# A change to a kernel

A Trainium2 kernel in raw Bass. Each change is traced through the code before it is run; then its result is given, and at the end why.

## The inputs

From the reference program:

~~~python
kernel_name = 'mk_perceiver_d2_seqx_r4_f1c90a'
~~~

The reference program's inputs, by name, type and shape:

~~~text
x: float32 [8, 64, 512]
ctx_1024: float32 [8, 1601, 256]
mask_BxS2_bf1: bool [8, 1601]
L0_xattn_Wq: float32 [512, 512]
L0_xattn_bq: float32 [512]
L0_xattn_Wk: float32 [256, 512]
L0_xattn_bk: float32 [512]
L0_xattn_Wv: float32 [256, 512]
L0_xattn_bv: float32 [512]
L0_xattn_Wkv_dca: float32 [256, 1024]
L0_xattn_bkv_dca: float32 [1024]
L0_xattn_qn_w: float32 [32]
L0_xattn_qn_b: float32 [32]
L0_xattn_kn_w: float32 [32]
L0_xattn_kn_b: float32 [32]
L0_xattn_kn_dca_w: float32 [32]
L0_xattn_kn_dca_b: float32 [32]
L0_xattn_Wo: float32 [512, 512]
L0_xattn_bo: float32 [512]
L0_attn_W_Q: float32 [16, 128, 512]
L0_attn_W_K: float32 [16, 128, 512]
L0_attn_W_V: float32 [16, 128, 512]
L0_attn_W_O: float32 [16, 512, 128]
L0_ffn_gate_w: float32 [8, 512]
L0_ffn_w_up: float32 [1408, 512]
L0_ffn_w_gate: float32 [1408, 512]
L0_ffn_w_down: float32 [512, 1408]
L0_ffn_up_A: float32 [8, 16, 512]
L0_ffn_up_B: float32 [8, 1408, 16]
L0_ffn_gate_A: float32 [8, 16, 512]
L0_ffn_gate_B: float32 [8, 1408, 16]
L0_ffn_down_A: float32 [8, 16, 1408]
L0_ffn_down_B: float32 [8, 512, 16]
L1_xattn_Wq: float32 [512, 2048]
L1_xattn_Wk: float32 [256, 1024]
L1_xattn_Wv: float32 [256, 1024]
L1_xattn_Wo: float32 [2048, 512]
L1_attn_w_qkv: float32 [2560, 512]
L1_attn_w_o: float32 [512, 2048]
L1_ffn_w_up: float32 [1024, 512]
L1_ffn_w_down: float32 [512, 1024]
~~~

## The kernel

This version passes the check below. Parts that the changes do not touch are left out, as marked.

~~~python
from contextlib import ExitStack
import numpy as np
import concourse.bass as bass
import concourse.mybir as mybir
F32 = mybir.dt.float32
F32R = mybir.dt.float32r
BF16 = mybir.dt.bfloat16
U8 = mybir.dt.uint8
U32 = mybir.dt.uint32
ALU = mybir.AluOpType
ACT = mybir.ActivationFunctionType
AX = mybir.AxisListType
P = 128
B, S, D = 8, 64, 512
T = B * S // P
DC = D // P
KEYS, DKV = 1601, 256
CC = DKV // P
BANK = 512
FULL = KEYS // P
BIG = 1.0e30
# ... lines 22 to 32 left out
    def sb(self, name, shape, dt=F32):
        return self.stack.enter_context(self.nc.sbuf_tensor(f"{self.name}_{name}", shape, dt))
    def psum(self):
        return self.stack.enter_context(self.nc.psum_tensor(f"{self.name}_ps", [P, 8, BANK], F32))
    def sem(self, name):
        Stage.held.append(self.nc.alloc_semaphore(f"{self.name}_{name}"))
        return Stage.held[-1]
class Bank:
    def __init__(self, st, ps, index, uses):
        self.at, self.uses = ps[:, index, :], uses
# ... lines 43 to 73 left out
        self.sem, self.n = st.sem(name), 0
# ... lines 75 to 79 left out
    def __init__(self, st, c, ps, banks=(0, 1), transposed=True):
# ... lines 81 to 126 left out
def load_x(nc, c, x):
    with Stage(nc, "load") as st:
        loaded = st.sem("loaded")
        with nc.Block() as block:
            @block.sync
            def _(sp):
                sp.dma_start(c.X[:, :, :], x.rearrange("b s d -> (b s) d").rearrange("(t p) d -> p t d", p=P)
                             ).then_inc(loaded, 16)
                sp.dma_start(c.ident[:, :], c.tables["identity"]).then_inc(loaded, 16)
# ... lines 136 to 148 left out
class SmallSoftmax:
    def __init__(self, st, scale, mask, groups=T, keys=P):
        self.scale, self.mask, self.groups, self.keys = scale, mask, groups, keys
        self.logits = [st.sb(f"logits{i}", [P, groups, keys]) for i in range(2)]
        self.probs = [st.sb(f"probs{i}", [P, groups, keys]) for i in range(2)]
        self.rowmax = st.sb("rowmax", [P, 2, groups])
        self.rowsum = st.sb("rowsum", [P, 2, groups])
        self.scores_ready = st.sem("scores_ready")
        self.masked = st.sem("masked")
        self.max_done = st.sem("max_done")
        self.shifted = st.sem("shifted")
        self.exp_done = st.sem("exp_done")
        self.sum_done = st.sem("sum_done")
        self.inverse_done = st.sem("inverse_done")
        self.probs_ready = st.sem("probs_ready")
        self.probs_flipped = st.sem("probs_flipped")
    def vector_before_exp(self, v, bank, par, n, released=None):
        L = self.logits[par]
        v.wait_ge(self.scores_ready, n + 1)
        v.tensor_tensor(L[:, :, :], bank.rearrange("p (t k) -> p t k", t=self.groups), self.mask, ALU.add
                        ).then_inc(self.masked, 1)
        v.wait_ge(self.masked, n + 3)
        if released is not None:
            v.sem_inc(released, 1)
        v.tensor_reduce(self.rowmax[:, par, :], L[:, :, :], AX.X, ALU.max).then_inc(self.max_done, 1)
        v.wait_ge(self.max_done, n + 1)
        v.tensor_tensor(L[:, :, :], L[:, :, :], spread(self.rowmax[:, par, :], self.keys), ALU.subtract
                        ).then_inc(self.shifted, 1)
    def scalar_exp(self, act, par, n):
        act.wait_ge(self.shifted, n + 1)
        act.wait_ge(self.probs_flipped, n + 1)
        act.activation(self.probs[par][:, :, :], self.logits[par][:, :, :], ACT.Exp, scale=self.scale
                       ).then_inc(self.exp_done, 1)
    def vector_after_exp(self, v, par, n):
        R = self.probs[par]
        v.wait_ge(self.exp_done, n + 1)
        v.tensor_reduce(self.rowsum[:, par, :], R[:, :, :], AX.X, ALU.add).then_inc(self.sum_done, 1)
        v.wait_ge(self.sum_done, n + 1)
        v.reciprocal(self.rowsum[:, par, :], self.rowsum[:, par, :]).then_inc(self.inverse_done, 1)
        v.wait_ge(self.inverse_done, n + 1)
        v.tensor_tensor(R[:, :, :], R[:, :, :], spread(self.rowsum[:, par, :], self.keys), ALU.mult
                        ).then_inc(self.probs_ready, 1)
H0, HD0 = 16, 32
HG0 = H0 // 4
DCA = 16
# ... lines 194 to 213 left out
def cross_attention_0(nc, c, d):
    with Stage(nc, "x0") as st:
        ps = st.psum()
        qT = st.sb("qT", [P, HG0, B * S])
# ... lines 218 to 235 left out
def x0_queries_and_side_keys(nc, c, d, ps, qT, wkv, bk, kn, ctxT, load_context):
    with Stage(nc, "x0a") as st:
# ... lines 238 to 259 left out
        sm = SmallSoftmax(st, SCALE0, mask[:, :].unsqueeze(1).broadcast_to([P, 4 * T, 2 * DCA]), 4 * T, 2 * DCA)
# ... lines 261 to 286 left out
        with nc.Block() as block:
            @block.sync
            def _(sp):
                def load(sem, dst, src):
                    sp.dma_start(dst, src).then_inc(sem, 16)
# ... lines 292 to 301 left out
                for j in range(4):
                    rows = slice(32 * j, 32 * j + 32)
                    for tile, w, bias in ((qn, d["L0_xattn_qn_w"], d["L0_xattn_qn_b"]), (kn, d["L0_xattn_kn_w"], d["L0_xattn_kn_b"]),
                                          (sn, d["L0_xattn_kn_dca_w"], d["L0_xattn_kn_dca_b"])):
                        for i, a in enumerate((w, bias)):
                            sp.dma_start(tile[rows, i:i + 1], a.rearrange("(p a) -> p a", a=1)).then_inc(loaded_m, 16)
                sp.dma_start(mask[:, :], c.tables["side_mask"]).then_inc(loaded_mask, 16)
                load_context(sp, d["ctx_1024"][0])
            @block.gpsimd
            def _(g):
                ln.gpsimd(g)
                for j in range(4):
                    rows = slice(32 * j, 32 * j + 32)
# ... lines 315 to 335 left out
            def _(v):
# ... lines 337 to 359 left out
                def center_weight(s, k):
                    src = wraw[s][:, k, :] if k < CC else braw[:, D * s:D * s + D]
                    dst = (exact[:, k, s, 0, :].rearrange("p (h d) -> p h d", d=HD0) if k < CC
# ... lines 363 to 393 left out
            def _(pe):
                pe.sem_inc(sm.probs_flipped, 2)
                pe.sem_inc(sm.masked, 2)
# ... lines 397 to 438 left out
                def scores(g):
                    pe.wait_ge(sm.masked, g + 1)
# ... lines 441 to 443 left out
                    mm.then_inc(sm.scores_ready, 1)
                def flip(g):
                    pe.wait_ge(sm.probs_ready, g + 1)
# ... lines 447 to 452 left out
                    mm.then_inc(sm.probs_flipped, 1)
# ... lines 454 to 473 left out
            def _(act):
# ... lines 475 to 493 left out
                for j in range(4):
                    rows = slice(32 * j, 32 * j + 32)
                    act.activation(kside[rows, :, :, 32 * j:32 * j + 32],
                                   ps[rows, T % 2, :].rearrange("p (g t n) -> p g t n", g=HG0, t=T), ACT.Identity,
                                   scale=sn[rows, 0:1], bias=sn[rows, 1:2]).then_inc(scaled, 1)
                act.wait_ge(vs_ready, 1)
                for t in range(T):
                    for j in range(4):
                        rows = slice(32 * j, 32 * j + 32)
# ... lines 503 to 506 left out
                def tail(g):
                    act.wait_ge(sm.probs_flipped, g + 3)
# ... lines 509 to 522 left out
def x0_main_attention(nc, c, d, ps, qT, wkv, bk, kn, ctxT, y, load_context, y_loaded, load_output):
    with Stage(nc, "x0b") as st:
# ... lines 525 to 531 left out
        kT = st.sb("kT", [P, 2, KT * P])
        sq = [st.sb(f"sq{g}", [P, 4 * P]) for g in range(2)]
        vn = st.sb("vn", [P, KT, 2, 8 * HD0])
# ... lines 535 to 589 left out
        begun, scored, kept, max_done = st.sem("begun"), st.sem("scored"), st.sem("kept"), st.sem("max_done")
# ... lines 591 to 594 left out
        apart = st.sem("apart")
# ... lines 596 to 607 left out
        with nc.Block() as block:
# ... lines 609 to 615 left out
            def _(pe):
                def make(seq, e):
# ... lines 618 to 621 left out
                    if kind == "Y":
# ... lines 623 to 626 left out
                        pe.sem_inc(apart, 1)
# ... lines 628 to 650 left out
                    if kind == "T":
                        _, half, j = e
                        rows = 32 * chunks[j][1]
                        pe.wait_ge(w_kept, 8 * seq + (4 * half + j + 1))
                        pe.transpose(out[:, 0:rows], wsb[0:rows, :], c.ident[0:rows, 0:rows]).then_inc(w_turned, 1)
# ... lines 656 to 681 left out
                def scores(seq, n, g, r):
                    half, kt, i = n // KT, n % KT, 2 * g + r
                    rows = slice(64 * r, 64 * r + 64)
# ... lines 685 to 687 left out
                def step(part, seq, n):
                    if part == "first" and n == 0:
# ... lines 690 to 692 left out
                        mm.then_inc(begun, 1)
# ... lines 694 to 721 left out
                    if n < TILES:
# ... lines 723 to 725 left out
                        pe.wait_ge(begun, TILES * seq + n + 1)
# ... lines 727 to 732 left out
                        if after:
                            mm.then_inc(begun, 1)
# ... lines 735 to 746 left out
                    if t is not None:
# ... lines 748 to 754 left out
                        if kt == FULL:
                            pe.sem_inc(apart, 1)
                        for h in range(8):
                            g, rows = h // 4, slice(32 * (h % 4), 32 * (h % 4) + 32)
# ... lines 759 to 764 left out
            def _(g_):
                def deviations(seq, half, j):
                    t0, n = chunks[j]
                    whole = n - (t0 + n == KT)
                    g_.wait_ge(w_done, 8 * seq + (4 * half + j + 1))
                    g_.sem_inc(apart, 1)
# ... lines 771 to 776 left out
                def step(part, seq, n):
                    t = lagged(part, n, LAG_SUB)
                    if t is not None and t % KT and not (part == "last" and t >= LATE):
# ... lines 780 to 782 left out
                        if kt == 1:
                            g_.wait_ge(sum_flipped, 2 * seq + t // KT + 1)
                            old = ring[0:m, slot_of(seq, t - 1), :]
                        else:
                            g_.wait_ge(summed, (KT - 1) * (2 * seq + t // KT) + (kt - 1))
                        g_.wait_ge(exp_done, TILES * seq + (t + 1))
                        g_.sem_inc(apart, 1)
                        g_.tensor_tensor(total[half][0:m, :], old, src, ALU.add).then_inc(summed, 1)
# ... lines 791 to 793 left out
                steps(lambda e: deviations(0, e[1], e[2]) if e[0] == "T" else None, step)
            @block.vector
            def _(v):
                v.memset(qbd[:, :, :], 0.0).then_inc(zeroed, 1)
                v.memset(headsum[:, :], 0.0).then_inc(zeroed, 1)
                v.memset(kT[:, :, MAIN0:KT * P], 0.0).then_inc(zeroed, 1)
# ... lines 800 to 838 left out
                def step(part, seq, n):
# ... lines 840 to 897 left out
                    if f is not None:
# ... lines 899 to 901 left out
                        for j in range(4):
                            rows = slice(32 * j, 32 * j + 32)
# ... lines 904 to 908 left out
                        token = (seq if f >= 0 else seq - 1) * S
# ... lines 910 to 915 left out
            def _(act):
                def take(seq, e):
# ... lines 918 to 925 left out
                    if e[0] == "K":
# ... lines 927 to 930 left out
                        act.activation(kT[:, g, k0:k0 + n], src[:, 0:n], ACT.Identity, bias=bias).then_inc(k_done, 1)
# ... lines 932 to 935 left out
                    if e[0] == "W":
                        _, half, j = e
                        rows = 32 * chunks[j][1]
# ... lines 939 to 941 left out
                        act.activation(wsb[0:rows, :], src[0:rows, 0:P], ACT.Copy).then_inc(w_kept, 1)
# ... lines 943 to 956 left out
                for hp in range(2):
                    for bp in range(2):
                        src = ps[64 * bp:64 * bp + 64, M_BANK, 0:16 * T].rearrange("p (t k a) -> p t k a", t=T, a=2)
                        dst = qshift[64 * hp:64 * hp + 64, :].rearrange("p (t a k) -> p t a k", t=T, a=2)
# ... lines 961 to 963 left out
                def place_queries(seq, half):
                    for j in range(4):
                        rows = slice(32 * j, 32 * j + 32)
                        act.activation(qbd[rows, 2 * half:2 * half + 2, S * j:S * j + S],
                                       qT[rows, 2 * half:2 * half + 2, seq * S:seq * S + S], ACT.Identity,
                                       scale=kn[rows, 0:1]).then_inc(q_placed, 1)
# ... lines 970 to 1015 left out
HA, HDA = 16, 128
def self_attention_0(nc, c, d):
    with Stage(nc, "a0") as st:
# ... lines 1019 to 1023 left out
        wvT = [st.sb(f"wvT{u}", [P, DC * P]) for u in range(2)]
        woT = [split_pair(f"woT{u}", [P, D]) for u in range(2)]
        xT = split_pair("xT", [P, DC, B * S])
# ... lines 1027 to 1029 left out
        pT = [st.sb(f"pT{u}", [P, T * P]) for u in range(2)]
        causal = st.sb("causal", [P, P])
        ln = NormTranspose(st, c, ps)
        sm = SmallSoftmax(st, HDA ** -0.5, causal[:, :].unsqueeze(1).broadcast_to([P, T, P]))
# ... lines 1034 to 1081 left out
        with nc.Block() as block:
            @block.sync
            def _(sp):
# ... lines 1085 to 1090 left out
                for u in range(2):
                    load_qkv(u, slice(u, u + 1))
                    load_out(u, slice(u, u + 1))
                    if u == 0:
                        sp.dma_start(causal[:, :], c.tables["causal"]).then_inc(mask_loaded, 16)
# ... lines 1096 to 1105 left out
            def _(pe):
                pe.sem_inc(sm.probs_flipped, 2)
                pe.sem_inc(sm.masked, 2)
# ... lines 1109 to 1115 left out
                def body(part, i, first):
                    for off, op, k in plan(part):
# ... lines 1118 to 1143 left out
                        if op == "S":
# ... lines 1145 to 1150 left out
                            mm.then_inc(sm.scores_ready, 1)
                        if op == "F":
                            pe.wait_ge(sm.probs_ready, h + 1)
# ... lines 1154 to 1174 left out
            def _(act):
# ... lines 1176 to 1180 left out
                def body(part, i, first):
                    for off, op, k in plan(part):
# ... lines 1183 to 1189 left out
                        if op == "W" and k == 2:
                            act.activation(wvT[u][:, :], src, ACT.Copy).then_inc(done, 1)
# ... lines 1192 to 1200 left out
                        if op == "F":
                            act.sem_inc(sm.probs_flipped, 1)
                            act.activation(pT[u][:, :], src, ACT.Copy).then_inc(done, 1)
# ... lines 1204 to 1207 left out
            def _(v):
# ... lines 1209 to 1212 left out
                for t in range(T):
                    v.wait_ge(x_hi, t + 1)
                    rows = slice(t * P, (t + 1) * P)
                    split(v, xT[0][:, :, rows], xT[1][:, :, rows], c.xT[:, :, rows]).then_inc(x_done, 1)
# ... lines 1217 to 1255 left out
def ffn_routing(nc, c, d, ps, cb, mk, a0, ad, bdT):
    with Stage(nc, "fr") as st:
# ... lines 1258 to 1282 left out
        with nc.Block() as block:
            @block.sync
            def _(sp):
                for dst, src in ((gw[:, :], d["L0_ffn_gate_w"]), (pick[:, :, :], c.tables["pick"]), (expert[:, :], c.tables["expert"]),
                                 (an[0][:, :], d["L0_ffn_up_A"].rearrange("e r d -> (e r) d")),
                                 (an[1][:, :], d["L0_ffn_gate_A"].rearrange("e r d -> (e r) d"))):
                    sp.dma_start(dst, src).then_inc(loaded, 16)
# ... lines 1290 to 1390 left out
def ffn_hidden(nc, c, d, ps, cb, mk, a0, ad, bdT):
    with Stage(nc, "fh") as st:
# ... lines 1393 to 1401 left out
        xT = split_pair("xT", [P, DC, B * S])
# ... lines 1403 to 1421 left out
        apart = st.sem("apart")
# ... lines 1423 to 1464 left out
        with nc.Block() as block:
            @block.sync
            def _(sp):
                def load(u, m):
                    rows = bass.ds(m * P, P)
                    for k, w in enumerate((d["L0_ffn_w_up"], d["L0_ffn_w_gate"])):
                        sp.dma_start(wn[u][k][:, :], w[rows, :]).then_inc(loaded[u], 16)
                    sp.dma_start(adn[u][:, :], d["L0_ffn_down_A"][:, :, rows].rearrange("e r h -> (e r) h")).then_inc(loaded[u], 16)
                    for k, w in enumerate((d["L0_ffn_up_B"], d["L0_ffn_gate_B"])):
                        sp.dma_start(bn[u][k][:, :].rearrange("p (e r) -> p e r", e=E),
                                     w[:, rows, :].rearrange("e p r -> p e r")).then_inc(loaded[u], 16)
# ... lines 1476 to 1478 left out
                def reload(u, m):
                    sp.wait_ge(w_done, 3 * m - 3)
                    sp.sem_inc(apart, 1)
                    load(u, m)
                    sp.wait_ge(wd_done, m - 1)
                    sp.sem_inc(apart, 1)
# ... lines 1485 to 1493 left out
            def _(pe):
# ... lines 1495 to 1498 left out
                def body(part, i, first):
                    for off, op, k in plan(part):
                        u, h = (off + 1) % 2, first + off
                        nth = nth_of_parity(part, i, off)
                        if op in "WLD":
# ... lines 1504 to 1508 left out
                            pe.sem_inc(apart, 1)
# ... lines 1510 to 1546 left out
            def _(act):
                for sem in (silu_done, silu_done):
                    act.sem_inc(sem, 1)
                for j in range(DC):
                    act.activation(xT[0][:, j, :], c.xT[:, j, :], ACT.Copy).then_inc(x_hi, 1)
# ... lines 1552 to 1573 left out
            def _(g_):
                def body(part, i, first):
                    for off, op, k in plan(part):
                        u, h = (off + 1) % 2, first + off
                        if op == "G" and k == 1:
                            hi, lo = (a[:, bass.ds(h, 1), :].rearrange("p a n -> p (a n)") for a in mixed)
                            g_.wait_ge(both_done, h + 1)
                            g_.sem_inc(apart, 1)
                            g_.tensor_copy(hi, both[u][:, :]).then_inc(mixed_hi, 1)
                            g_.wait_ge(mixed_hi, h + 1)
                            g_.sem_inc(apart, 1)
                            split(g_, hi, lo, both[u][:, :]).then_inc(mixed_done, 1)
                steps(g_, body)
            @block.vector
            def _(v):
# ... lines 1589 to 1597 left out
                def body(part, i, first):
                    for off, op, k in plan(part):
# ... lines 1600 to 1614 left out
                        if op == "G":
# ... lines 1616 to 1620 left out
                            if k == 1:
                                v.wait_ge(ch_done, 2 * h + 2)
                                if part != "prologue":
                                    v.wait_ge(mixed_done, h)
                                    v.sem_inc(apart, 1)
# ... lines 1626 to 1661 left out
def x1_queries(nc, c, d, ps, qz, wkT, mask8, load_context, mask_loaded):
    with Stage(nc, "x1a") as st:
# ... lines 1664 to 1666 left out
        xT = [st.sb(f"xT{i}", [P, DC, B * S], F32R) for i in ("hi", "lo")]
# ... lines 1668 to 1674 left out
        with nc.Block() as block:
            @block.sync
            def _(sp):
# ... lines 1678 to 1684 left out
                for b in range(B):
                    keys = d["mask_BxS2_bf1"][b:b + 1, :]
                    sp.dma_start(mask8[KT * b:KT * b + FULL, :], keys[:, 0:FULL * P].rearrange("a (t p) -> (a t) p", p=P)
                                 ).then_inc(mask_loaded, 16)
                    sp.dma_start(mask8[KT * b + FULL:KT * b + KT, 0:TAIL1], keys[:, FULL * P:KEYS]).then_inc(mask_loaded, 16)
# ... lines 1690 to 1735 left out
            def _(v):
                ln.vector(v)
                for t in range(T):
                    rows = slice(t * P, (t + 1) * P)
                    v.wait_ge(x_hi, t + 1)
                    split(v, xT[0][:, :, rows], xT[1][:, :, rows], c.xT[:, :, rows]).then_inc(x_done, 1)
# ... lines 1742 to 1744 left out
def x1_attention(nc, c, d, ps, qz, wkT, y, mask8, load_context, y_loaded, mask_loaded):
    with Stage(nc, "x1b") as st:
# ... lines 1747 to 1755 left out
        py = st.sb("py", [P, CC, COLS])
# ... lines 1757 to 1797 left out
        apart = st.sem("apart")
# ... lines 1799 to 1807 left out
        with nc.Block() as block:
# ... lines 1809 to 1817 left out
            def _(pe):
                def make_piece(seq, kind, i, ch, number):
# ... lines 1820 to 1822 left out
                    if kind == "Y":
                        t0, n = QUADS1[i]
                        pe.wait_ge(y_loaded[i], 16 * seq + 16)
                        for t in range(n):
                            m = size(t0 + t)
                            mm = pe.transpose(out[:, t * P:t * P + m], y[0:m, t0 + t, ch * P:(ch + 1) * P],
                                              c.ident[0:m, 0:m])
# ... lines 1830 to 1837 left out
                pe.transpose(ps[:, X_BANK, 0:KT * B], mask_rows[0:KT * B, :], c.ident[0:KT * B, 0:KT * B]
# ... lines 1839 to 1842 left out
                def step(part, seq, par, n):
                    f = half_at(part, n, 14)
                    if f is not None:
                        pe.wait_ge(rowmax_done, 2 * seq + f + 1)
                        if not (part == "first" and f == 0):
                            pe.wait_ge(shifted, TILES * seq + KT * f)
                        for t in range(4):
                            mm = pe.transpose(ps[:, M_BANK, t * P:(t + 1) * P],
                                              rowmax[:, f % 2, t:t + 1].broadcast_to([P, P]), c.ident[:, :])
                        mm.then_inc(max_spread, 1)
                    f = half_at(part, n, 28)
                    if f is not None:
                        pe.wait_ge(summed, (KT - 1) * (2 * seq + f + 1))
                        pe.wait_ge(rowmax_done, 2 * B if part == "last" and f == 1 else 2 * seq + f + 2)
                        for t in range(4):
                            mm = pe.transpose(ps[:, X_BANK, t * P:(t + 1) * P], total[f % 2][:, t * P:(t + 1) * P], c.ident[:, :])
                        mm.then_inc(sum_flipped, 1)
                    f = half_at(part, n, 29)
                    if f is not None:
                        pe.wait_ge(rowsum_done, 3 * (2 * seq + f) + 3)
                        for t in range(4):
                            mm = pe.transpose(ps[:, X_BANK, t * P:(t + 1) * P],
                                              inverse[:, f % 2, t:t + 1].broadcast_to([P, P]), c.ident[:, :])
                        mm.then_inc(sum_spread, 1)
                    if n < TILES:
# ... lines 1868 to 1872 left out
                        if not (part == "first" and n < 2):
# ... lines 1874 to 1880 left out
                    if f is not None:
                        pe.wait_ge(max_done, (KT - 1) * (2 * seq + f + 1))
                        pe.wait_ge(out_done, 2 * seq + f + 1)
                        for t in range(4):
                            mm = pe.transpose(ps[:, X_BANK, t * P:(t + 1) * P], run[f % 2][:, t * P:(t + 1) * P], c.ident[:, :])
                        mm.then_inc(max_flipped, 1)
                    t = lagged(part, n, LAG_PV)
                    if t is not None:
# ... lines 1889 to 1893 left out
                        for ch in range(CC):
                            if kt == 0 and not (part == "first" and t == 0):
# ... lines 1896 to 1905 left out
                    if f is not None:
                        pe.wait_ge(normed, 2 * (2 * seq + f) + 2)
                        if part == "first":
# ... lines 1909 to 1917 left out
            def _(g_):
                def step(part, seq, par, n):
                    t = lagged(part, n, LAG_SUB)
                    if t is not None and t % KT:
# ... lines 1922 to 1924 left out
                        if kt == 1:
                            g_.wait_ge(sum_flipped, 2 * seq + t // KT + 1)
                            old = ring[0:m, key_slot(par, t - 1, LIFE), :]
                        else:
                            g_.wait_ge(summed, (KT - 1) * (2 * seq + t // KT) + (kt - 1))
                        g_.wait_ge(exp_done, TILES * seq + (t + 1))
                        g_.sem_inc(apart, 1)
                        g_.tensor_tensor(total[half][0:m, :], old, src, ALU.add).then_inc(summed, 1)
                    kt = n - SPLIT_FROM
                    if 0 <= kt < KT:
                        m = size(kt)
                        hi, lo = (a[0:m, kt, :] for a in yv)
                        g_.wait_ge(yv_hi, KT * seq + (kt + 1))
                        split(g_, hi, lo, y[0:m, kt, :]).then_inc(yv_done, 1)
                steps(g_, step)
# ... lines 1940 to 2007 left out
            def _(act):
# ... lines 2009 to 2016 left out
                set_keymask(slice(0, KT))
                for number, (kind, i, ch) in enumerate(AHEAD.values()):
                    high_piece(kind, i, ch, number)
                def step(part, seq, par, n):
                    f = half_at(part, n, 30)
                    if f is not None:
                        act.wait_ge(pv_done, TILES * seq + KT * f + KT)
                        if not (part == "first" and f == 0):
# ... lines 2025 to 2031 left out
                    if t is not None:
                        kt = t % KT
                        m = size(kt)
                        if not (part == "first" and t < 4):
# ... lines 2036 to 2065 left out
                    if 0 <= kt < KT:
                        m = size(kt)
                        if part == "first":
# ... lines 2069 to 2074 left out
                    if f is not None:
                        act.wait_ge(out_full, 2 * seq + f + 2)
                        heads = slice(8 * (f % 2), 8 * (f % 2) + 8)
# ... lines 2078 to 2128 left out
HR, KVR, HDR = 32, 4, 64
PAIRSR = HR // KVR // 2
def self_attention_1(nc, c, d, load_after, gpsimd_after, scalar_after):
    with Stage(nc, "a1") as st:
# ... lines 2133 to 2136 left out
        wkvn = [st.sb(f"wkvn{k}", [HDR, D]) for k in range(2)]
        wT = [split_pair(f"wT{u}", [P, DC * P]) for u in range(2)]
        woT = [split_pair(f"woT{u}", [P, D]) for u in range(2)]
        wkT = split_pair("wkT", [P, DC, 2, HDR])
        wvT = st.sb("wvT", [P, DC, HDR])
        xT = split_pair("xT", [P, DC, B * S])
# ... lines 2143 to 2145 left out
        straight = st.sb("straight", [P, B * S])
        crossed = st.sb("crossed", [P, B * S])
        cosine, sine = st.sb("cosine", [P, B * S]), st.sb("sine", [P, B * S])
        turn = st.sb("turn", [P, P])
# ... lines 2150 to 2159 stand in the diff
        x_hi, x_done = st.sem("x_hi"), st.sem("x_done")
        wT_hi, wT_done = st.sem("wT_hi"), st.sem("wT_done")
        wo_hi, wo_done = st.sem("wo_hi"), st.sem("wo_done")
        kv_hi, kv_done = st.sem("kv_hi"), st.sem("kv_done")
        z_hi, z_done = st.sem("z_hi"), st.sem("z_done")
        v_done = st.sem("v_done")
        plain_done = st.sem("plain_done")
        straight_done = st.sem("straight_done")
# ... lines 2168 to 2173 stand in the diff
            return [(off + {"W": 1, "Q": 1, "A": 1, "N": -1, "F": -1, "V": -1, "O": -2}.get(w[0], 0), w[0], int(w[1:] or 0))
                    for w in text.split()]
        HEAD = "N W R1 R0 O F0 F1 G S Q V C"
        INNER = "N W R0 O F0 F1 G S Q V"
# ... lines 2178 to 2220 left out
        with nc.Block() as block:
            @block.sync
            def _(sp):
# ... lines 2224 to 2229 left out
                def load_kv(g):
                    for k in range(2):
                        sp.dma_start(wkvn[k][:, :], w[bass.ds(g * HDR + (HR + KVR * k) * HDR, HDR), :]
                                     ).then_inc(kv_loaded, 16)
                def reload(u, m):
                    sp.wait_ge(wT_done, m - 1)
                    sp.sem_inc(apart, 1)
                    load_query(u, m)
                    sp.wait_ge(wo_done, m - 1)
                    sp.sem_inc(apart, 1)
# ... lines 2240 to 2248 stand in the diff
                with sp.Fori(0, KVR - 1) as g:
                    sp.wait_ge(kv_done, 2 * g + 2)
                    sp.sem_inc(apart, 1)
# ... lines 2252 to 2254 left out
                for j in range(2):
                    reload(j, PAIRS - 2 + j)
                load_after(sp)
# ... lines 2258 to 2264 stand in the diff
                            continue
                        n = rotation_no(part, i, off, k)
                        src = plain[2 if k else off % 2]
                        g_.wait_ge(plain_done, n + 1)
                        g_.wait_ge(rotated, n + 1)
                        g_.sem_inc(apart, 1)
                        g_.tensor_tensor(straight[:, :], src[:, :], cosine[:, :], ALU.mult).then_inc(straight_done, 1)
                steps(g_, body)
                gpsimd_after(g_)
            @block.tensor
            def _(pe):
                pe.sem_inc(sm.probs_flipped, 2)
                pe.sem_inc(sm.masked, 2)
                ln.tensor(pe)
# ... lines 2279 to 2285 stand in the diff
                def body(part, i, first):
                    for off, op, k in plan(part):
                        u, m, g = off % 2, first + off, head_no(part, i, off)
                        nth = (PAIRSR // 2 * i if part != "prologue" else -2) + (1 + off // 2)
                        outs = [wait_free(pe, part, i, name) for name in fills(off, op, k)]
                        if outs:
                            out, done = outs[0]
                        if op == "W":
                            pe.wait_ge(wn_loaded[u], 16 * nth + 16)
                            pe.sem_inc(apart, 1)
                            for j in range(DC):
                                mm = pe.transpose(out[:, j * P:(j + 1) * P], wn[u][:, j * P:(j + 1) * P], c.ident[:, :])
                            mm.then_inc(done, 1)
                        if op == "G":
                            pe.wait_ge(won_loaded[u], 16 * nth + 16)
                            pe.sem_inc(apart, 1)
                            for j in range(DC):
                                mm = pe.transpose(out[:, j * P:(j + 1) * P], won[u][:, j, :], c.ident[:, :])
                            mm.then_inc(done, 1)
                        if op == "A":
                            if k == 0:
                                pe.wait_ge(kv_loaded, 32 * g + 32)
                            pe.sem_inc(apart, 1)
                            for j in range(DC):
                                mm = pe.transpose(out[:, j * HDR:(j + 1) * HDR], wkvn[k][:, j * P:(j + 1) * P],
                                                  c.ident[0:HDR, 0:HDR])
                            mm.then_inc(done, 1)
                        if op in "BQ":
# ... lines 2314 to 2319 left out
                            for j in range(DC):
                                mm = matmul3(pe, out, [a[:, j, :] for a in w], [a[:, j, :] for a in xT],
                                             start=(j == 0), stop=(j == DC - 1))
                            mm.then_inc(done, 1)
# ... lines 2324 to 2333 stand in the diff
                            pe.matmul(out, turn[:, :], plain[2 if k else u][:, :], start=True, stop=True).then_inc(done, 1)
                        if op == "S":
                            pe.wait_ge(rotated, rotation_no(part, i, off, 0) + 2)
                            for _out, early in outs:
                                pe.sem_inc(early, 1)
# ... lines 2339 to 2365 stand in the diff
                            final = part == "last" and off == 1
                            for t in range(T):
                                mm = matmul3(pe, ps[:, 4 + t, :], [a[:, t * P:(t + 1) * P] for a in zT[u]],
                                             [a[:, :] for a in woT[u]], start=False, stop=final, skip_group_check=True)
# ... lines 2370 to 2373 left out
            def _(act):
                ln.scalar(act)
                for t in range(T):
                    act.wait_ge(ln.xT_done, t + 1)
                    act.activation(xT[0][:, :, t * P:(t + 1) * P], c.xT[:, :, t * P:(t + 1) * P], ACT.Copy
                                   ).then_inc(x_hi, 1)
                def body(part, i, first):
                    for off, op, k in plan(part):
                        u, m, g = off % 2, first + off, head_no(part, i, off)
                        if op in "NOR":
                            continue
                        if op == "S":
                            for half in range(2):
                                sm.scalar_exp(act, half, 2 * m + half)
# ... lines 2388 to 2393 left out
                        if op == "A":
                            both = src[:, 0:DC * HDR].rearrange("p (j n) -> p j n", n=HDR)
# ... lines 2396 to 2398 left out
                            else:
                                act.activation(wvT[:, :, :], both, ACT.Copy).then_inc(done, 1)
# ... lines 2401 to 2403 left out
                            act.sem_inc(plain_done, 1)
                        if op == "C":
                            act.activation(vn[:, :], src[:, 0:T * HDR], ACT.Copy).then_inc(done, 1)
                            wait_copied(act, part, i, (off, op, k))
# ... lines 2408 to 2414 stand in the diff
                scalar_after(act)
            @block.vector
            def _(v):
                for sem in (*free, rotated):
                    v.sem_inc(sem, 1)
                v.memset(zeros[:, :].bitcast(F32), 0.0).then_inc(zeroed, 1)
                ln.vector(v)
                for t in range(T):
# ... lines 2423 to 2429 stand in the diff
                        if op in "WGV":
                            src, done = wait_full(v, part, i, (off, op, k))
                            hi_done, lo_done, (hi, lo) = {"W": (wT_hi, wT_done, wT[u]), "G": (wo_hi, wo_done, woT[u]),
                                                          "V": (z_hi, z_done, zT[u])}[op]
# ... lines 2434 to 2437 left out
                        if op == "A":
                            if k == 0:
                                src, done = wait_full(v, part, i, (off, op, k))
                                v.wait_ge(kv_hi, 2 * g + 2)
                                both = src[:, 0:DC * HDR].rearrange("p (j n) -> p j n", n=HDR)
# ... lines 2443 to 2446 left out
                        if op == "R":
# ... lines 2448 to 2450 left out
                            v.tensor_tensor(crossed[:, :], src, sine[:, :], ALU.mult).then_inc(done, 1)
                            wait_copied(v, part, i, (off, op, k))
                            v.wait_ge(straight_done, n + 1)
                            v.tensor_tensor((kT if k else qT[u])[:, :], straight[:, :], crossed[:, :], ALU.add
                                            ).then_inc(rotated, 1)
# ... lines 2456 to 2462 stand in the diff
                steps(v, body)
                for t in range(T):
                    v.wait_ge(projected, t + 1)
# ... lines 2466 to 2470 left out
def self_attention_1_and_ffn(nc, c, d):
    with Stage(nc, "fw") as st:
# ... lines 2473 to 2479 left out
        def load(sp):
            sp.dma_start(hada[:, :], c.tables["hadamard"]).then_inc(hada_loaded, 16)
# ... lines 2482 to 2501 left out
def ternary_ffn(nc, c, d, wn, signed, wsum, loaded, signs_done, sums_done, low):
    with Stage(nc, "tf") as st:
# ... lines 2504 to 2509 left out
        half = st.sb("half", [P, 2, 2])
        xT = [st.sb(f"xT{i}", [P, DC, B * S], F32R) for i in ("hi", "lo")]
# ... lines 2512 to 2533 left out
        with nc.Block() as block:
            @block.gpsimd
            def _(g):
                ln.gpsimd(g)
                for t in range(T):
                    rows = slice(t * P, (t + 1) * P)
                    g.wait_ge(x_hi, t + 1)
                    split(g, xT[0][:, :, rows], xT[1][:, :, rows], c.xT[:, :, rows]).then_inc(x_done, 1)
            @block.tensor
            def _(pe):
# ... lines 2544 to 2554 left out
                def transform(n):
                    t, down = items[n]
                    if down:
                        for o in range(2):
# ... lines 2559 to 2561 left out
                            for j in range(4):
                                m = 4 * o + j
                                mm = pe.transpose(ps[:, o, j * P:(j + 1) * P], h[t % 2][:, m * P:(m + 1) * P], c.ident[:, :])
                            mm.then_inc(h_flipped, 1)
                        x2 = hT
                    else:
                        pe.wait_ge(x_done, t + 1)
                        x2 = [a[:, :, t * P:(t + 1) * P] for a in xT]
# ... lines 2570 to 2580 left out
                def multiply(n):
# ... lines 2582 to 2585 left out
                    for j in range(chunks):
                        at = (j // 4) * 1024 + (j % 4) * P
                        mm = pe.transpose(out[:, at:at + P], xq[n % 2][:, j * P:(j + 1) * P], identb[:, :])
# ... lines 2589 to 2620 left out
            def _(act):
                def copy_weights(k):
                    for m in range(8):
# ... lines 2624 to 2626 left out
                        dst = wT[0][:, :, m * P:(m + 1) * P] if k == 0 else wT[1][:, m, :].rearrange("p (j n) -> p j n", n=P)
                        act.activation(dst, src, ACT.Copy).then_inc(w_free, 1)
# ... lines 2629 to 2655 left out
                for t in range(T):
                    act.wait_ge(ln.flipped, t + 1)
                    act.activation(c.xT[:, :, t * P:(t + 1) * P],
                                   ps[:, ln.banks[t % 2], :].rearrange("p (k n) -> p k n", k=DC), ACT.Copy).then_inc(ln.xT_done, 1)
                    act.wait_ge(ln.xT_done, t + 1)
                    act.activation(xT[0][:, :, t * P:(t + 1) * P], c.xT[:, :, t * P:(t + 1) * P], ACT.Copy).then_inc(x_hi, 1)
# ... lines 2662 to 2672 left out
            def _(v):
# ... lines 2674 to 2715 left out
                v.tensor_copy(identb[:, :], c.ident[:, :]).then_inc(constants_ready, 1)
# ... lines 2717 to 2730 left out
def constants():
# ... lines 2732 to 2734 left out
    causal = np.where(same & (q[None, :] <= q[:, None]), 0.0, -BIG).astype(np.float32)
# ... lines 2736 to 2739 left out
    n = np.arange(HDR // 2, dtype=np.float32)
    angle = (np.arange(S, dtype=np.float32)[None, :] / (np.float32(10000.0) ** (2 * n / HDR))[:, None]).astype(np.float32)
    rotary = lambda f: np.ascontiguousarray(np.tile(f(angle).astype(np.float32), (P // n.size, B)))
    turn = np.zeros((P, P), np.float32)
    for m in range(P):
        first = m % HDR < HDR // 2
        turn[m + HDR // 2 if first else m - HDR // 2, m] = -1.0 if first else 1.0
# ... lines 2747 to 2749 left out
    return {"cosine": rotary(np.cos), "sine": rotary(np.sin), "turn": turn, "hadamard": hadamard, "causal": causal, "pick": pick, "expert": expert, "identity": np.eye(P, dtype=np.float32), "side_mask": side}
class Chip:
    def __init__(self, sb, tables):
        self.X = sb("X", [P, T, D])
        self.xn = sb("xn", [P, T, D])
        self.xT = sb("xT", [P, DC, B * S])
        self.ident = sb("ident", [P, P])
        self.minus_half = sb("minus_half", [P, 16])
        self.tables = tables
def program(nc, d, tables, out, layers):
    with ExitStack() as stack:
        c = Chip(lambda name, shape: stack.enter_context(nc.sbuf_tensor(name, shape, F32)), tables)
# ... lines 2762 to 2788 left out
~~~

## The check

Each version is built for the chip and then run in the instruction-level simulator with its race detector on. The run must end, and the outputs must be finite and agree with the reference within bounds. A version can fail by a data race, a semaphore race, a deadlock, NaN or inf, wrong values, a read of memory that it has not written, or a refusal by the build. The simulator fills memory that was never written with NaN and refuses most reads of bytes that still belong to an earlier tile.

## Change 1, to the kernel above

~~~diff
--- before.py
+++ after.py
@@ -2150,10 +2150,10 @@
         qT = [st.sb(f"qT{i}", [P, B * S]) for i in range(2)]
         kT = st.sb("kT", [P, B * S])
         vn = st.sb("vn", [P, T * HDR])
-        pT = [st.sb(f"pT{u}", [P, T * P]) for u in range(2)]
-        causal = st.sb("causal", [P, P])
+        pT = [st.sb(f"pT{u}", [P, T * S]) for u in range(2)]
+        causal = st.sb("causal", [P, S])
         ln = NormTranspose(st, c, ps)
-        sm = SmallSoftmax(st, HDR ** -0.5, causal[:, :].unsqueeze(1).broadcast_to([P, T, P]))
+        sm = SmallSoftmax(st, HDR ** -0.5, causal[:, :].unsqueeze(1).broadcast_to([P, T, S]), keys=S)
         wn_loaded = [st.sem(f"wn_loaded{u}") for u in range(2)]
         won_loaded = [st.sem(f"won_loaded{u}") for u in range(2)]
         kv_loaded, tables_loaded, zeroed = st.sem("kv_loaded"), st.sem("tables_loaded"), st.sem("zeroed")
@@ -2168,6 +2168,7 @@
         rotated = st.sem("rotated")
         apart = st.sem("apart")
         projected = st.sem("projected")
+        begun = st.sem("begun")
         full = [st.sem(f"full{i}") for i in range(4)]
         free = [st.sem(f"free{i}") for i in range(4)]
         def window(off, text):
@@ -2240,9 +2241,11 @@
                     load_out(u, m)
                 load_kv(0)
                 load_query(0, 0)
-                for dst, src in ((turn, c.tables["turn"]), (cosine, c.tables["cosine"]), (sine, c.tables["sine"]),
-                                 (causal, c.tables["causal"])):
+                for dst, src in ((turn, c.tables["turn"]), (cosine, c.tables["cosine"]), (sine, c.tables["sine"])):
                     sp.dma_start(dst[:, :], src).then_inc(tables_loaded, 16)
+                for b in range(2):
+                    sp.dma_start(causal[S * b:S * b + S, :], c.tables["causal"][S * b:S * b + S, S * b:S * b + S]
+                                 ).then_inc(tables_loaded, 16)
                 load_query(1, 1)
                 load_out(0, 0)
                 load_out(1, 1)
@@ -2258,7 +2261,7 @@
             @block.gpsimd
             def _(g_):
                 ln.gpsimd(g_)
-                g_.wait_ge(tables_loaded, 64)
+                g_.wait_ge(tables_loaded, 80)
                 def body(part, i, first):
                     for off, op, k in plan(part):
                         if op != "R":
@@ -2279,7 +2282,7 @@
                 pe.wait_ge(ln.xT_done, T)
                 pe.wait_ge(x_done, T)
                 pe.wait_ge(zeroed, 1)
-                pe.wait_ge(tables_loaded, 64)
+                pe.wait_ge(tables_loaded, 80)
                 for t in range(T):
                     pe.matmul(ps[:, 4 + t, :], zeros[:, :], xT[0][:, 0, :], start=True, stop=False,
                               skip_group_check=True)
@@ -2324,10 +2327,13 @@
                         if op == "C":
                             pe.wait_ge(kv_done, 2 * g + 2)
                             pe.sem_inc(apart, 1)
-                            for t in range(T):
+                            for n in range(T):
                                 for j in range(DC):
-                                    mm = pe.matmul(out[:, t * HDR:(t + 1) * HDR], c.xT[:, j, t * P:(t + 1) * P],
-                                                   wvT[:, j, :], start=(j == 0), stop=(j == DC - 1))
+                                    for r in range(2):
+                                        first = (4 * (n // 2) + 2 * r + n % 2) * S
+                                        mm = pe.matmul(out[r * S:r * S + S, n * HDR:(n + 1) * HDR],
+                                                       c.xT[:, j, first:first + S], wvT[:, j, :],
+                                                       start=(j == 0), stop=(j == DC - 1))
                             mm.then_inc(done, 1)
                         if op == "R":
                             pe.wait_ge(plain_done, rotation_no(part, i, off, k) + 1)
@@ -2339,27 +2345,37 @@
                             for t in range(T):
                                 for half in range(2):
                                     rows = slice(HDR * half, HDR * half + HDR)
-                                    mm = pe.matmul(outs[half][0][:, t * P:(t + 1) * P], qT[u][rows, t * P:(t + 1) * P],
-                                                   kT[rows, t * P:(t + 1) * P], start=True, stop=True)
+                                    for b in range(2):
+                                        at = slice(t * P + b * S, t * P + b * S + S)
+                                        mm = pe.matmul(outs[half][0][b * S:b * S + S, t * S:(t + 1) * S],
+                                                       qT[u][rows, at], kT[rows, at], start=True, stop=True)
                                     if t == T - 1:
                                         mm.then_inc(sm.scores_ready, 1)
                         if op == "F":
                             pe.wait_ge(sm.probs_ready, 2 * m + k + 1)
                             pe.sem_inc(apart, 1)
-                            for t in range(T):
-                                mm = pe.transpose(out[:, t * P:(t + 1) * P], sm.probs[k][:, t, :], c.ident[:, :])
+                            pairs = sm.probs[k][:, :, :].rearrange("p t k -> p (t k)")
+                            for s in range(T // 2):
+                                mm = pe.transpose(out[:, s * P:(s + 1) * P], pairs[:, s * P:(s + 1) * P], c.ident[:, :])
                             mm.then_inc(done, 1)
                         if op == "V":
                             for half in range(2):
                                 wait_copied(pe, part, i, (off, "F", half))
                             pe.wait_ge(v_done, g + 1)
                             pe.sem_inc(apart, 1)
-                            for t in range(T):
-                                for half in range(2):
-                                    mm = pe.matmul(out[HDR * half:HDR * half + HDR, t * P:(t + 1) * P],
-                                                   vn[:, t * HDR:(t + 1) * HDR], pT[half][:, t * P:(t + 1) * P],
-                                                   start=True, stop=True)
-                            mm.then_inc(done, 1)
+                            for r in range(2):
+                                if r:
+                                    pe.wait_ge(begun, m + 1)
+                                    pe.sem_inc(apart, 1)
+                                keys = slice(r * S, r * S + S)
+                                for n in range(T):
+                                    s, b = n // 2, n % 2
+                                    at = slice((2 * s + r) * P + b * S, (2 * s + r) * P + b * S + S)
+                                    for half in range(2):
+                                        mm = pe.matmul(out[HDR * half:HDR * half + HDR, at],
+                                                       vn[keys, n * HDR:(n + 1) * HDR],
+                                                       pT[half][keys, n * S:(n + 1) * S], start=True, stop=True)
+                                mm.then_inc(done if r else begun, 1)
                         if op == "O":
                             pe.wait_ge(z_done, m + 1)
                             pe.wait_ge(wo_done, m + 1)
@@ -2408,7 +2424,7 @@
                             act.sem_inc(v_done, 1)
                         if op == "F":
                             act.sem_inc(sm.probs_flipped, 1)
-                            act.activation(pT[k][:, :], src, ACT.Copy).then_inc(done, 1)
+                            act.activation(pT[k][:, :], src[:, 0:T * S], ACT.Copy).then_inc(done, 1)
                         if op == "V":
                             act.activation(zT[u][0][:, :], src, ACT.Copy).then_inc(z_hi, 1)
                 steps(act, body)
@@ -2423,7 +2439,7 @@
                     v.wait_ge(x_hi, t + 1)
                     rows = slice(t * P, (t + 1) * P)
                     split(v, xT[0][:, :, rows], xT[1][:, :, rows], c.xT[:, :, rows]).then_inc(x_done, 1)
-                v.wait_ge(tables_loaded, 64)
+                v.wait_ge(tables_loaded, 80)
                 def body(part, i, first):
                     for off, op, k in plan(part):
                         u, m, g = off % 2, first + off, head_no(part, i, off)
@@ -2456,7 +2472,7 @@
                         if op == "S":
                             for half in range(2):
                                 src, done = wait_full(v, part, i, (off, op, half))
-                                sm.vector_before_exp(v, src, half, 2 * m + half, released=done)
+                                sm.vector_before_exp(v, src[:, 0:T * S], half, 2 * m + half, released=done)
                         if op == "N":
                             for half in range(2):
                                 sm.vector_after_exp(v, half, 2 * m + half)
~~~

### Trace

1. The hunks in order.
- Tiles: `pT[u]` and `causal` shrink to `[P, 256]` and `[P, 64]`; `SmallSoftmax` gets `keys=S`, so logits and probs are `[P, 4, 64]`.
- A new semaphore `begun` is added.
- The sync queue loads three tables plus two diagonal blocks of `causal`.
- The gpsimd, PE and vector waits on `tables_loaded` go from 64 to 80.
- PE "C": V values go to `out[r*S.., n*HDR..]`. New Python names are `n`, `r` and `first`.
- PE "S": scores are computed per 64 x 64 block.
- PE "F": two transposes replace four.
- PE "V": two passes over `r`, with `begun` between them.
- Scalar "F" copies 256 columns. Vector "S" passes `src[:, 0:T * S]`.

2. Table count. The loads are turn, cosine, sine and two causal pieces: 5 x 16 = 80. All three printed waits ask for the full 80, so no partial count is used. The blocks are `[0:64, 0:64]` and `[64:128, 64:128]`, which fill all 128 partitions of `causal` before the vector engine reads it.

3. Scores layout. For t=0, b=1, `at` = 64:128 and the output is partitions 64:128, columns 0:64. For t=3, b=1, `at` = 448:512 and the columns are 192:256. Every partition of columns 0:256 is written, and vector reads exactly those as `(t k)` with t=4, k=64. Do different row tiles share a bank? The row tile is `HDR * half` and the bank is `outs[half]`, so within this op a bank sees one row tile. The two values of `b` are column tiles, which the Trainium skill's PSUM page allows in one bank on disjoint partitions. The increment sits on the b=1 matmul at t=3, and the TensorE page says matmuls complete in program order. This place closes.

4. Flip layout. `pairs[:, s*128:(s+1)*128]` holds t=2s and t=2s+1. Its transpose puts key rows at `r*64 + key` with t = 2s+r, and columns at `s*128 + b*64 + q`. `pT` columns `n*64` with n = 2s+b select the same block. For n=3, r=1: s=1, b=1, columns 192:256, t=3. The destination `at` is 3*128 + 64 = 448:512, the right tokens. The scalar copy of 256 columns covers both transposes.

5. V values. The token offset is `(4*(n//2) + 2*r + n%2)*S`. For n=3, r=1 it is (4+2+1)*64 = 448, which matches step 4. For n=1, r=0 it is 64, also matching t=0, b=1. The two open groups r=0 and r=1 are on partitions 0:64 and 64:128, thus in different quadrants, so one `start` does not clear the other's bits. The next n starts after the previous groups ended. The values are right.

6. "V" ordering. r=0 uses row tile 0 and r=1 uses row tile 64, both into one bank. The r=0 pass ends with `mm.then_inc(done if r else begun, 1)`, and r=1 starts with `pe.wait_ge(begun, m + 1)`. With one V per pair, pair m=0 brings `begun` to 1 and pair 15 brings it to 16, provided `m` is the true pair. Is it?

7. Where does `m` come from? The PE body is `def body(part, i, first):` and each trip computes `u, m, g = off % 2, first + off, head_no(part, i, off)`. The new C code assigns `first = (4 * (n // 2) + 2 * r + n % 2) * S` in that same function. The parameter is rebound. After C, `first` is 448 (n=3, j=3, r=1) for every later trip of the `for off, op, k in plan(part)` loop. If C is the last entry of the plan, this is harmless.

8. Position of C in the plan. `HEAD` ends with C, but `INNER` windows exist as well, and the body that assembles the windows is left out. Printed lines fix the layout. `nth` is `PAIRSR // 2 * i + 1 + off // 2`, with PAIRSR = 4, and in the prologue `-2 + 1 + off // 2`. As nth is pair number // 2 for the two buffers, `first` is 4i+2 in the loop and -2 in the prologue. The line `final = part == "last" and off == 1` agrees: first = 14 in the last part gives pair 15. A key/value head changes at pairs 0, 4, 8 and 12, so at off = 2. `HEAD`, which holds R1 and C, must therefore be the window at off = 2. Pair off = 3 (pair 1 in the prologue, pair 4i+5 in the loop) needs its own S, and that is an `INNER` window after `HEAD`.

9. The first trips by hand, in the prologue. The HEAD window at off base 2 runs its S for pair 0, then Q, then C. C leaves `first` = 448. The next window is "N W R0 F0 F1 G S Q V" with base 3. W and R0 do not use `m`. F0 has off = 3 - 1 = 2, and its pair should be -2 + 2 = 0 with the wait `probs_ready >= 1`. Instead m = 448 + 2 = 450, and `pe.wait_ge(sm.probs_ready, 2 * m + k + 1)` asks for 901.

10. Can `probs_ready` reach 901? It rises by one in each `vector_after_exp`, two per pair and 16 pairs, so 32 in all. The vector engine cannot go on either, for PE issues no more scores. If F0 were somehow absent from the prologue, the loop part meets the same wait in its window after HEAD, and V would wait for `begun` at 451. The wait can never be met.

11. Other engines' bodies have their own `first`, which is not changed, so they use the true pair. They wait for PE's fills and stop too. The other renamed variable `n` in C is not read in a later printed branch before being set.

12. Weighing. Layout, counts, masks and PSUM tile order are all consistent. The rebinding of `first` is met on every schedule, in the first window after the first C, and comes ahead of any output. Its values are ordinary integers, so nothing in the printed code makes the build object. The forecast is that PE waits for ever on `probs_ready`. The remaining doubt is the unseen assembly of the windows.

Verdict before the run: it deadlocks (chance of passing: 4 in 100).

### Result

The version deadlocked.

~~~text
DeadlockException: Deadlock detected!
simulate(): machine quiescent with 30 timeline(s) still parked — deadlock:
  core 0 I-23133: parked on SemWait { wait: SyncWait { sync_type: semaphore, id: 132, ant_name: Some("a1_wo_done"), wait_mode: sem_ge_reg, wait_value: None, wait_reg: Some("SP_tmp_23107") }, receive_overhead_ns: 0 }
  core 0 I-23215: parked on SemWait { wait: SyncWait { sync_type: semaphore, id: 138, ant_name: Some("a1_plain_done"), wait_mode: sem_ge_imm, wait_value: Some(3), wait_reg: None }, receive_overhead_ns: 8 }
  core 0 I-23461: parked on SemWait { wait: SyncWait { sync_type: semaphore, id: 130, ant_name: Some("a1_wT_done"), wait_mode: sem_ge_imm, wait_value: Some(452), wait_reg: None }, receive_overhead_ns: 29 }
  core 0 I-24464: parked on SemWait { wait: SyncWait { sync_type: semaphore, id: 144, ant_name: Some("a1_full0"), wait_mode: sem_ge_imm, wait_value: Some(4), wait_reg: None }, receive_overhead_ns: 8 }
  core 0 I-24466:
~~~

## Trying a fix

Step 7 found it: C rebinds `first` to 448. The cut message's `a1_wT_done` at 452 is 448 + 3 + 1, likely Q's wait at off 3, earlier than step 9's 901. A repair needs a separate name for the token offset, leaving the parameter intact; no other printed body repeats the slip.

~~~diff
--- before.py
+++ after.py
@@ -2331,7 +2331,7 @@
                                 for j in range(DC):
                                     for r in range(2):
-                                        first = (4 * (n // 2) + 2 * r + n % 2) * S
+                                        token = (4 * (n // 2) + 2 * r + n % 2) * S
                                         mm = pe.matmul(out[r * S:r * S + S, n * HDR:(n + 1) * HDR],
-                                                       c.xT[:, j, first:first + S], wvT[:, j, :],
+                                                       c.xT[:, j, token:token + S], wvT[:, j, :],
                                                        start=(j == 0), stop=(j == DC - 1))
                             mm.then_inc(done, 1)
~~~

With `token` for the offset, `first` stays the pair base after C, so Q, F, V and O wait for counts that are reached. The matmul operands stay the same. The deadlock hid everything after the first C: the 64-wide layouts of F and V and the `begun` wait between row tiles run for the first time. Steps 3 to 6 check them on paper, so the remaining risk is modest and lies mostly in left-out lines. Chance of passing: 88 in 100.

The patched version passed the check.

The run confirms that the patched version ends and agrees with the reference in the simulator; it was not run on a chip. The patch cures the fault, adds no wait and gives up nothing of the change. Reading 452 as Q's wait guesses at left-out lines. The message proves a wait on `a1_wT_done` for 452; which line of the body makes it stays unproven.

## Why change 1 failed

The deciding rule is Python name binding, read from the code: a parameter assigned inside `def body(part, i, first):` keeps its new value until that call ends, in every later trip of the plan loop. Before the change the C branch assigned only `t`, `j` and `mm`, from which no pair number is computed. A chip would hang too, because the immediate 452 is built into the instruction and `wT_done`, which counts pairs, cannot reach it with 16 pairs; the Trainium skill's hang page names unsatisfiable waits as a usual cause.

The trace in hindsight. The forecast was right. Step 7 decided it, by finding the rebound parameter. Step 1 is false where it lists `first` among the new Python names: it is a parameter of `body`.

Step 9 is false about what is met first. It has F0 ask for 901 as the first wait after C. The message shows a wait on `a1_wT_done` instead, so an operation that waits on the weights came after C and before that F0. Step 12's "PE waits for ever on `probs_ready`" falls with it. Its "in the first window after the first C" is unsupported too: the printed table gives Q the offset of its window plus 1, so if the parked wait is that of a Q at off = 3, it belongs to the window at off = 2, where step 8 puts C itself. On that reading step 9's order "then Q, then C" is false as well, for that Q came after a C.

Steps 8 and 9 rested on a guess about the left-out window assembly. The first run settles the doubt in step 7 whether C is last in its plan: it is not. The patched version's pass bears out the verdict of step 12 that layout, counts and masks are consistent, as far as the simulator checks them.

To carry over. When a branch inside a builder function gains a new Python temporary, check its name against the function's parameters and against every other name that later code, later trips of the enclosing loop included, reads before setting it again. Semaphore thresholds computed from such a name deserve the first look.
